# A change to a kernel

A Trainium2 kernel in Tile for eight cores. Each change is traced through the code before it is run; then its result is given, and at the end why.

## The reference

~~~python
import numpy as np
import jax
import jax.numpy as jnp
def _softmax(x, axis=-1):
    return jax.nn.softmax(x, axis=axis)
def _gelu(x):
    return jax.nn.gelu(x, approximate=True)
def _silu(x):
    return jax.nn.silu(x)
def _sigmoid(x):
    return jax.nn.sigmoid(x)
def _layernorm(x, axis=-1, eps=1e-05):
    m = jnp.mean(x, axis=axis, keepdims=True)
    v = jnp.var(x, axis=axis, keepdims=True)
    return (x - m) / jnp.sqrt(v + eps)
def _scatter_add(tgt, idx, src, axis=0):
    return tgt.at[idx].add(src)
def _segment_sum(src, seg, n):
    return jax.ops.segment_sum(src, seg, n)
kernel_name = 'mk_seq_preln_d1_jaxref_r4_85e362'
def setup_float32(seed: int=0):
    np.random.seed(seed)
    _w = jnp.asarray
    def _L0_attn_setup():
        import jax, jax.numpy as jnp
        import numpy as np
        B, S, D, H = (2, 512, 256, 16)
        HD = D // H
        key = jax.random.key(0)
        ks = jax.random.split(key, 5)
        return {'x': jax.random.normal(ks[0], (B, S, D), dtype=jnp.float32), 'qkv_w': jax.random.normal(ks[1], (3 * D, D), dtype=jnp.float32) * (1.0 / np.sqrt(D)), 'qkv_b': jax.random.normal(ks[2], (3 * D,), dtype=jnp.float32) * 0.02, 'proj_w': jax.random.normal(ks[3], (D, D), dtype=jnp.float32) * (1.0 / np.sqrt(D)), 'proj_b': jax.random.normal(ks[4], (D,), dtype=jnp.float32) * 0.02}
    _L0_attn_in = _L0_attn_setup()
    def _L0_ffn_setup():
        import jax, jax.numpy as jnp
        import numpy as np
        FP8_MAX = 448.0
        key = jax.random.key(0)
        k_x, k_w, k_b = jax.random.split(key, 3)
        B, S, IN, OUT = (4, 2048, 256, 256)
        x = jax.random.normal(k_x, (B, S, IN), dtype=jnp.float32)
        w_fp32 = jax.random.normal(k_w, (OUT, IN), dtype=jnp.float32)
        weight_fp8 = w_fp32.astype(jnp.float8_e4m3fn).astype(jnp.float32)
        bias = jax.random.normal(k_b, (OUT,), dtype=jnp.float32)
        input_scale = jnp.ones((1,), dtype=jnp.float32)
        weight_scale = jnp.ones((1,), dtype=jnp.float32)
        return {'x': x, 'weight_fp8': weight_fp8, 'bias': bias, 'input_scale': input_scale, 'weight_scale': weight_scale}
    _L0_ffn_in = _L0_ffn_setup()
    _d = {'L0_attn_x': _L0_attn_in['x'], 'L0_attn_qkv_w': _L0_attn_in['qkv_w'], 'L0_attn_qkv_b': _L0_attn_in['qkv_b'], 'L0_attn_proj_w': _L0_attn_in['proj_w'], 'L0_attn_proj_b': _L0_attn_in['proj_b'], 'L0_ffn_weight_fp8': _L0_ffn_in['weight_fp8'], 'L0_ffn_bias': _L0_ffn_in['bias'], 'L0_ffn_input_scale': _L0_ffn_in['input_scale'], 'L0_ffn_weight_scale': _L0_ffn_in['weight_scale']}
    _x0 = _d['L0_attn_x']
    _d['L0_attn_x'] = jax.random.normal(jax.random.fold_in(jax.random.key(0), 1), (16, 512, 256), dtype=_x0.dtype)
    del _x0
    return _d
def reference_float32(L0_attn_x, L0_attn_qkv_w, L0_attn_qkv_b, L0_attn_proj_w, L0_attn_proj_b, L0_ffn_weight_fp8, L0_ffn_bias, L0_ffn_input_scale, L0_ffn_weight_scale):
    def _L0_attn_ref(x, qkv_w, qkv_b, proj_w, proj_b):
        import jax, jax.numpy as jnp
        import numpy as np
        B, S, D, H = (2, 512, 256, 16)
        HD = D // H
        b, s, d = x.shape
        qkv = jnp.einsum('bsd,ed->bse', x, qkv_w) + qkv_b
        qkv = qkv.reshape(b, s, 3, H, HD)
        q = jnp.transpose(qkv[:, :, 0], (0, 2, 1, 3))
        k = jnp.transpose(qkv[:, :, 1], (0, 2, 1, 3))
        v = jnp.transpose(qkv[:, :, 2], (0, 2, 1, 3))
        scale = 1.0 / jnp.sqrt(jnp.asarray(HD, dtype=x.dtype))
        scores = jnp.einsum('bhqe,bhke->bhqk', q, k) * scale
        attn = jax.nn.softmax(scores, axis=-1)
        out = jnp.einsum('bhqk,bhke->bhqe', attn, v)
        out = jnp.transpose(out, (0, 2, 1, 3)).reshape(b, s, d)
        out = jnp.einsum('bsd,ed->bse', out, proj_w) + proj_b
        return out
    def _L0_ffn_ref(x, weight_fp8, bias, input_scale, weight_scale):
        import jax, jax.numpy as jnp
        import numpy as np
        FP8_MAX = 448.0
        x_q = jnp.clip(x / input_scale, -FP8_MAX, FP8_MAX)
        x_dq = x_q.astype(jnp.float8_e4m3fn).astype(x.dtype) * input_scale
        w_dq = weight_fp8 * weight_scale
        out = jnp.einsum('bsi,oi->bso', x_dq, w_dq) + bias
        return out
    x = L0_attn_x
    x = x + _L0_attn_ref(_layernorm(x, axis=-1), L0_attn_qkv_w, L0_attn_qkv_b, L0_attn_proj_w, L0_attn_proj_b)
    x = x + _L0_ffn_ref(_layernorm(x, axis=-1), L0_ffn_weight_fp8, L0_ffn_bias, L0_ffn_input_scale, L0_ffn_weight_scale)
    return x
_drawn_inputs = setup_float32
def setup_float32(seed=0):
    import zlib
    import numpy as np
    out = dict(_drawn_inputs(seed))
    spreads = {}
    factors = {}
    for name, (base, spread) in spreads.items():
        noise = np.random.default_rng([zlib.crc32(name.encode()), seed]).standard_normal(out[name].shape)
        drawn = base * np.exp(spread * noise) if base else spread * noise
        out[name] = jnp.asarray(drawn.astype(out[name].dtype))
    for name, factor in factors.items():
        out[name] = (out[name] * factor).astype(out[name].dtype)
    return out
def setup_inputs():
    return {k: jnp.asarray(v).astype(jnp.bfloat16) for k, v in setup_float32(0).items()}
def reference(**inputs):
    out = reference_float32(**{k: v.astype(jnp.float32) for k, v in inputs.items()})
    return jax.tree.map(lambda v: v.astype(jnp.bfloat16), out)
~~~

## The kernel

This version passes the check below.

~~~python
from contextlib import ExitStack
import numpy as np
import concourse.bass as bass
from concourse import mybir
from concourse.masks import make_identity
F32 = mybir.dt.float32
I32 = mybir.dt.int32
BF16 = mybir.dt.bfloat16
ALU = mybir.AluOpType
ACTF = mybir.ActivationFunctionType
P = 128
S = 512
D = 256
H = 16
NB = 2
NT = S // P
GROUPS = [list(range(8))]
CHUNKS = [(0, 0, 2), (0, 2, 2), (1, 0, 2), (1, 2, 1), (1, 3, 1)]
def input_shard_spec():
    return {"L0_attn_x": (("core_a", "core_b", "hbm"), None, None)}
def kernel(tc, ins, outs):
    nc = tc.nc
    eng = mybir.EngineType
    with ExitStack() as es:
        const = es.enter_context(tc.sbuf_pool(name="const", bufs=1))
        every = [const.tile([P, 8, nq * D], BF16, name=f"every{c}") for c, (_, _, nq) in enumerate(CHUNKS)]
        cc = es.enter_context(
            tc.collective(replica_groups=GROUPS, shared_outs=[e[:] for e in every], sems=len(CHUNKS) + 1)
        )
        es.enter_context(tc.manual_schedule(engines={eng.PE, eng.Activation, eng.DVE, eng.Pool}))
        body(tc, nc, es, const, ins, outs[0], every, cc)
def body(tc, nc, es, const, ins, out, every, cc):
    work = es.enter_context(tc.sbuf_pool(name="work", bufs=2))
    small = es.enter_context(tc.sbuf_pool(name="small", bufs=4))
    ptp = es.enter_context(tc.sbuf_pool(name="ptp", bufs=8))
    psS = es.enter_context(tc.psum_pool(name="psS", bufs=3))
    psO = es.enter_context(tc.psum_pool(name="psO", bufs=1))
    psM = es.enter_context(tc.psum_pool(name="psM", bufs=1))
    x_d = ins["L0_attn_x"]
    bt = const.tile([P, P], BF16, name="bt")
    wqT = const.tile([P, 2, 4, 4, 32], BF16, name="wqT")
    nc.gpsimd.memset(wqT[:, 0, 0, 0, 0:2], 0.0)
    zeros = const.tile([P, S], BF16, name="zeros")
    nc.gpsimd.memset(zeros[:, 0:2], 0.0)
    nc.vector.memset(zeros[:], 0.0)
    nc.vector.memset(wqT[:], 0.0)
    nc.gpsimd.memset(bt[:], 0.0)
    x_sb = [const.tile([P, NT, D], BF16, name=f"x{b}") for b in range(NB)]
    wqkv = const.tile([P, 6, D], BF16, name="wqkv")
    wp = const.tile([P, 2, D], BF16, name="wp")
    wf = const.tile([P, 2, D], BF16, name="wf")
    w_d = ins["L0_attn_qkv_w"].rearrange("(c p) d -> p c d", p=P)
    xr = [x_d[b].rearrange("(p t) d -> p t d", p=P) for b in range(NB)]
    qb = ins["L0_attn_qkv_b"]
    nc.sync.dma_start(out=x_sb[0][:, 0:2, :], in_=xr[0][:, 0:2, :])
    nc.scalar.dma_start(out=wqkv[:, 0:4:2, :], in_=w_d[:, 0:4:2, :])
    nc.sync.dma_start(out=wqkv[:, 1:4:2, :], in_=w_d[:, 1:4:2, :])
    nc.sync.dma_start(out=x_sb[0][:, 2:4, :], in_=xr[0][:, 2:4, :])
    nc.sync.dma_start(out=wqkv[:, 4:6, :], in_=w_d[:, 4:6, :])
    for par in range(2):
        nc.sync.dma_start(
            out=bt[par:4:2, :].rearrange("G (i e) -> G i e", i=4)[:, :, 16 * par : 16 * par + 16],
            in_=qb[0:D].rearrange("(G i q e) -> q G i e", G=2, i=4, q=2)[par],
        )
    nc.sync.dma_start(out=bt[32:36, :], in_=qb[D : 3 * D].rearrange("(k p) -> k p", p=P))
    nc.sync.dma_start(out=wp[:], in_=ins["L0_attn_proj_w"].rearrange("(c p) d -> p c d", p=P))
    nc.sync.dma_start(out=wf[:], in_=ins["L0_ffn_weight_fp8"].rearrange("(c p) d -> p c d", p=P))
    pb_row = const.tile([1, 2, D], BF16, name="pb_row")
    nc.sync.dma_start(out=pb_row[:, 0, :], in_=ins["L0_attn_proj_b"].rearrange("(o d) -> o d", o=1))
    nc.sync.dma_start(out=pb_row[:, 1, :], in_=ins["L0_ffn_bias"].rearrange("(o d) -> o d", o=1))
    sc_in = const.tile([P, 2], BF16, name="sc_in")
    for i, n in enumerate(("L0_ffn_input_scale", "L0_ffn_weight_scale")):
        nc.sync.dma_start(out=sc_in[:, i : i + 1], in_=ins[n].rearrange("(o d) -> o d", o=1).to_broadcast([P, 1]))
    nc.sync.dma_start(out=x_sb[1][:], in_=xr[1])
    ident = const.tile([P, P], BF16, name="ident")
    make_identity(nc, ident[:])
    nhalf = const.tile([P, 8], F32, name="nhalf")
    nc.gpsimd.memset(nhalf[:], -0.5)
    ones = const.tile([P, P], BF16, name="ones")
    nc.gpsimd.memset(ones[:], 1.0)
    vaug = [const.tile([P, NT, H, 32], BF16, name=f"vaug{b}") for b in range(NB)]
    wkT = const.tile([P, 2, D], BF16, name="wkT")
    wvT = const.tile([P, 2, D], BF16, name="wvT")
    wpT = const.tile([P, 2, D], BF16, name="wpT")
    wfT = const.tile([P, 2, D], BF16, name="wfT")
    qT = [const.tile([P, 4, S], BF16, name=f"qT{b}") for b in range(NB)]
    kT = [const.tile([P, 2, S], BF16, name=f"kT{b}") for b in range(NB)]
    xn = [const.tile([P, NT, D], BF16, name=f"xn{b}") for b in range(NB)]
    xnT = [const.tile([P, 2, S], BF16, name=f"xnT{b}") for b in range(NB)]
    xb = [const.tile([P, NT, D], F32, name=f"xb{b}") for b in range(NB)]
    A = [const.tile([P, NT, D], BF16, name=f"A{b}") for b in range(NB)]
    R = const.tile([P, NB, NT, 4, 4], F32, name="R")
    bqk = const.tile([P, 36], F32, name="bqk")
    bv = const.tile([P, 2], BF16, name="bv")
    bias_bc = const.tile([P, 2, D], F32, name="bias_bc")
    cs = const.tile([P, 1], F32, name="cs")
    rin = const.tile([P, 1], F32, name="rin")
    cs_abs = const.tile([P, 1], F32, name="cs_abs")
    is2 = const.tile([P, 2], F32, name="is2")
    def ps(pool, tag, shape, dt=F32):
        return pool.tile(shape, dt, name=tag, tag=tag)
    def norm_stats(srcs, mv):
        sts = [small.tile([P, 6], F32, name="st") for _ in srcs]
        for st, s in zip(sts, srcs):
            nc.vector.bn_stats(out=st[:], in_=s)
        for i, st in enumerate(sts):
            nc.vector.bn_aggr(out=mv[:, i, :], in_=st[:])
    def rstd(mv, rs, n):
        nc.gpsimd.tensor_scalar(out=rs, in0=mv[:, :, 1], scalar1=1.0, scalar2=1e-5, op0=ALU.mult, op1=ALU.add)
        nc.gpsimd.tensor_tensor(out=rs, in0=rs, in1=nhalf[:, :n], op=ALU.pow)
    mv0 = [const.tile([P, 2, 2], F32, name=f"mv0_{i}") for i in range(4)]
    rs0 = [const.tile([P, 2], F32, name=f"rs0_{i}") for i in range(4)]
    def ln_stats(b, hf):
        i = 2 * b + hf
        norm_stats([x_sb[b][:, 2 * hf + u, :] for u in range(2)], mv0[i])
        rstd(mv0[i], rs0[i][:], 2)
    def ln_norm(b, hf):
        i = 2 * b + hf
        for u in range(2):
            nc.vector.tensor_scalar(
                out=xn[b][:, 2 * hf + u, :], in0=x_sb[b][:, 2 * hf + u, :], scalar1=mv0[i][:, u, 0:1],
                scalar2=rs0[i][:, u : u + 1], op0=ALU.subtract, op1=ALU.mult,
            )
    def ln_norm_pool(b, hf):
        i = 2 * b + hf
        nm = const.tile([P, 2], F32, name=f"nm{i}")
        nc.gpsimd.tensor_tensor(out=nm[:], in0=mv0[i][:, :, 0], in1=rs0[i][:], op=ALU.mult)
        nc.gpsimd.tensor_scalar(out=nm[:], in0=nm[:], scalar1=-1.0, scalar2=0.0, op0=ALU.mult, op1=ALU.add)
        for u in range(2):
            nc.gpsimd.tensor_scalar(
                out=xn[b][:, 2 * hf + u, :], in0=x_sb[b][:, 2 * hf + u, :], scalar1=rs0[i][:, u : u + 1],
                scalar2=nm[:, u : u + 1], op0=ALU.mult, op1=ALU.add,
            )
    def ln_T(b, ts, pool, tag):
        pt = ps(pool, tag, [P, 2, len(ts) * P], BF16)
        for u, t in enumerate(ts):
            for k in range(2):
                nc.tensor.transpose(pt[:, k, u * P : (u + 1) * P], xn[b][:, t, k * P : (k + 1) * P], ident[:])
        nc.vector.tensor_copy(xnT[b][:, :, ts[0] * P : (ts[-1] + 1) * P], pt[:])
    def proj_mm(dst, b, w, c0, n):
        kind, g = w
        for k in range(2):
            lhsT = wqT[:, k, g].rearrange("p i e -> p (i e)") if kind == "q" else wkT[:, k, g * P : (g + 1) * P]
            nc.tensor.matmul(
                dst, lhsT=lhsT, rhs=xnT[b][:, k, c0 : c0 + n], start=(k == 0), stop=(k == 1), skip_group_check=True
            )
    def proj_dst(b, w, c0, n):
        kind, g = w
        return (qT if kind == "q" else kT)[b][:, g, c0 : c0 + n], (bqk[:, g : g + 1] if kind == "q" else bqk[:, 32 + g : 33 + g])
    def qk(b, items):
        pq = ps(psM, "m", [P, S])
        o = 0
        for w, c0, n in items:
            proj_mm(pq[:, o : o + n], b, w, c0, n)
            o += n
        (k0, g0), c0, n = items[0]
        if len(items) == 2 and items[1][0] == (k0, g0 + 1) and k0 == "q":
            nc.vector.tensor_tensor(
                out=qT[b][:, g0 : g0 + 2, c0 : c0 + n], in0=pq[:].rearrange("p (g n) -> p g n", g=2),
                in1=bqk[:, g0 : g0 + 2].unsqueeze(2).to_broadcast([P, 2, n]), op=ALU.add,
            )
            return
        o = 0
        for w, c0, n in items:
            dst, bias = proj_dst(b, w, c0, n)
            nc.vector.tensor_scalar_add(dst, pq[:, o : o + n], bias)
            o += n
    def vproj(b, hf):
        vproj_evac(b, hf, vproj_mm(b, hf, psM, "m"))
    def vproj_mm(b, hf, pool, tag):
        pv = ps(pool, tag, [P, 2, D])
        for u in range(2):
            for k in range(2):
                t = 2 * hf + u
                nc.tensor.matmul(
                    pv[:, u, :], lhsT=xnT[b][:, k, t * P : (t + 1) * P], rhs=wvT[:, k, :], start=(k == 0),
                    stop=(k == 1), skip_group_check=True,
                )
        return pv
    def vproj_evac(b, hf, pv):
        nc.vector.tensor_copy(
            vaug[b][:, 2 * hf : 2 * hf + 2, :, 0:16], pv[:].rearrange("p t (h i) -> p t h i", i=16)
        )
    def w_T(pt, w, cs_):
        for k in range(2):
            for i, c in enumerate(cs_):
                nc.tensor.transpose(pt[:, k, i, :], w[:, c, k * P : (k + 1) * P], ident[:])
    def wpf_T():
        pt = ps(psM, "m", [P, 2, 2, 2, P], BF16)
        w_T(pt[:, 0], wp, (0, 1))
        w_T(pt[:, 1], wf, (0, 1))
        for i, wT in enumerate((wpT, wfT)):
            nc.vector.tensor_copy(wT[:].rearrange("p k e -> p (k e)"), pt[:, i].rearrange("p k c e -> p (k c e)"))
    rows = const.tile([1, 2, D], BF16, name="rows")
    rhi = const.tile([1, D], F32, name="rhi")
    def bias_rows():
        pv = ps(psM, "m", [1, D])
        for k in range(2):
            nc.tensor.matmul(pv[:], lhsT=bv[:, k : k + 1], rhs=wpT[:, k, :], start=(k == 0), stop=(k == 1))
        nc.vector.tensor_add(rhi[:], pv[:], pb_row[:, 0, :])
        nc.vector.tensor_copy(rows[:, 0, :], rhi[:])
        nc.vector.tensor_sub(rows[:, 1, :], rhi[:], rows[:, 0, :])
        sin32 = const.tile([P, 1], F32, name="sin32")
        nc.vector.tensor_copy(sin32[:], sc_in[:, 0:1])
        nc.vector.tensor_mul(cs[:], sc_in[:, 0:1], sc_in[:, 1:2])
        nc.vector.reciprocal(rin[:], sin32[:])
        isneg = const.tile([P, 1], F32, name="isneg")
        nc.vector.tensor_scalar(out=isneg[:], in0=sin32[:], scalar1=0.0, scalar2=-2.0, op0=ALU.is_lt, op1=ALU.mult)
        nc.vector.tensor_scalar_add(isneg[:], isneg[:], 1.0)
        nc.vector.tensor_mul(cs_abs[:], cs[:], isneg[:])
        nc.vector.tensor_mul(is2[:, 0:1], sin32[:], sin32[:])
        nc.vector.tensor_scalar_mul(is2[:, 1:2], is2[:, 0:1], 1e-5)
    def bias_all():
        pb = ps(psM, "m", [P, 2, D])
        for i, (lo, hi) in enumerate(((rows[:, 0, :], rows[:, 1, :]), (pb_row[:, 1, :], None))):
            nc.tensor.matmul(pb[:, i, :], lhsT=ones[0:1, :], rhs=lo, start=True, stop=hi is None, skip_group_check=True)
            if hi is not None:
                nc.tensor.matmul(pb[:, i, :], lhsT=ones[0:1, :], rhs=hi, start=False, stop=True, skip_group_check=True)
        nc.vector.tensor_copy(bias_bc[:], pb[:])
        add_bias(0)
    def add_bias(b):
        nc.gpsimd.tensor_tensor(
            out=xb[b][:], in0=x_sb[b][:], in1=bias_bc[:, 0:1, :].to_broadcast([P, NT, D]), op=ALU.add
        )
    rounds = []
    for c, (b, q0, nq) in enumerate(CHUNKS):
        kn = 4 // nq
        for g in range(4):
            for k0 in range(0, NT, kn):
                rounds.append((c, b, q0, nq, g, list(range(k0, k0 + kn))))
    NR = len(rounds)
    s_tiles, p_tiles = {}, {}
    o_tile = [None]
    warm_cols = {r: (256, 256) for r in (19, 20, 22, 24, 25, 26, 27, 28, 29, 30)}
    def scores(r):
        c, b, q0, nq, g, kts = rounds[r]
        ts = [ps(psS, "s", [P, 2, len(kts), nq * P]) for _ in range(2)]
        s_tiles[r] = ts
        for ki, kt in enumerate(kts):
            for j in range(4):
                nc.tensor.matmul(
                    ts[j // 2][:, j % 2, ki, :], lhsT=kT[b][32 * j : 32 * j + 32, g // 2, kt * P : (kt + 1) * P],
                    rhs=qT[b][32 * j : 32 * j + 32, g, q0 * P : (q0 + nq) * P], start=True, stop=True,
                    skip_group_check=True,
                )
    def exps(r):
        p_tiles[r] = []
        for t in s_tiles.pop(r):
            pT = ptp.tile(list(t.shape), BF16, name="pT", tag="pT")
            nc.scalar.activation(pT[:], t[:], ACTF.Exp, scale=0.25)
            p_tiles[r].append(pT)
    def pv(r):
        c, b, q0, nq, g, kts = rounds[r]
        ng = 4 if nq == 1 else 1
        if kts[0] == 0 and g % ng == 0:
            o = ps(psO, "o", [P, nq, ng, 4, 32])
            o_tile[0] = o
            nc.tensor.matmul(
                o[:].rearrange("p a g b c -> p (a g b c)"), lhsT=zeros[:, 0:P], rhs=zeros[:, 0 : nq * ng * P],
                start=True, stop=False, skip_group_check=True,
            )
        o = o_tile[0]
        for n in warm_cols.get(r, ()):
            nc.tensor.matmul(
                o[:].rearrange("p a g b c -> p (a g b c)")[:, 0:n], lhsT=zeros[:, 0:P], rhs=zeros[:, 0:n],
                start=False, stop=False, skip_group_check=True,
            )
        pts = p_tiles.pop(r)
        for j in range(4):
            for ki, kt in enumerate(kts):
                for q in range(nq):
                    nc.tensor.matmul(
                        o[:, q, g % ng, j, :], lhsT=pts[j // 2][:, j % 2, ki, q * P : (q + 1) * P],
                        rhs=vaug[b][:, kt, 8 * (g // 2) + 2 * j + g % 2, :], start=False, stop=(kt == NT - 1),
                        skip_group_check=True,
                    )
        if kts[-1] != NT - 1 or g % ng != ng - 1:
            return
        if ng == 1:
            rr = R[:, b, q0 : q0 + nq, g, :]
            nc.vector.reciprocal(rr, o[:, :, 0, :, 16])
            nc.vector.tensor_tensor(
                out=A[b][:, q0 : q0 + nq, P * (g // 2) : P * (g // 2) + P].rearrange(
                    "p t (j s i) -> p t j s i", s=2, i=16
                )[:, :, :, g % 2, :],
                in0=o[:, :, 0, :, 0:16], in1=rr.unsqueeze(3).to_broadcast([P, nq, 4, 16]), op=ALU.mult,
            )
        else:
            rr = R[:, b, q0, :, :]
            nc.vector.reciprocal(rr, o[:, 0, :, :, 16])
            for G in range(2):
                nc.vector.tensor_tensor(
                    out=A[b][:, q0, P * G : P * G + P].rearrange("p (j s i) -> p s j i", s=2, i=16),
                    in0=o[:, 0, 2 * G : 2 * G + 2, :, 0:16],
                    in1=rr[:, 2 * G : 2 * G + 2, :].unsqueeze(3).to_broadcast([P, 2, 4, 16]), op=ALU.mult,
                )
    def send(c, res, parts):
        b, q0, nq = CHUNKS[c]
        dst = out.rearrange("(r b) (p t) d -> b p r t d", b=NB, p=P)[b][:, :, q0 : q0 + nq, :]
        dst = dst.rearrange("p r t d -> p r (t d)")
        sems = [cc.sems[c + i] for i in range(len(parts))]
        for (p0, p1), sem in zip(parts, sems):
            inc = cc.remote_dma_broadcast_einops(
                every[c][p0:p1], res[p0:p1], remote_sem=sem, repeat="R p f -> S p R f"
            )
            cc.wait_inc(sem, inc, acquire=[every[c][p0:p1]])
        for p0, p1 in parts:
            nc.sync.dma_start(out=dst[p0:p1], in_=every[c][p0:p1])
    def post(c):
        b, q0, nq = CHUNKS[c]
        n = nq * P
        aT = work.tile([P, 2, n], BF16, name=f"aT{nq}")
        x1 = work.tile([P, nq, D], F32, name=f"x1{nq}")
        x1b = work.tile([P, nq, D], F32, name=f"x1b{nq}")
        y = work.tile([P, nq, D], F32, name=f"y{nq}")
        cc_ = work.tile([P, nq, D], F32, name=f"c{nq}")
        xq = work.tile([P, nq, D], BF16, name=f"xq{nq}")
        xqT = work.tile([P, 2, n], BF16, name=f"xqT{nq}")
        res = const.tile([P, nq, D], BF16, name=f"res{c}")
        def transposes(src, t0):
            pt = ps(psM, "m", [P, 2, n], BF16)
            for u in range(nq):
                for k in range(2):
                    nc.tensor.transpose(pt[:, k, u * P : (u + 1) * P], src[:, t0 + u, k * P : (k + 1) * P], ident[:])
            return pt
        def linear(lT, wT):
            pp = ps(psM, "m", [P, nq, D])
            for u in range(nq):
                for k in range(2):
                    nc.tensor.matmul(
                        pp[:, u, :], lhsT=lT[:, k, u * P : (u + 1) * P], rhs=wT[:, k, :], start=(k == 0),
                        stop=(k == 1), skip_group_check=True,
                    )
            return pp
        def s1():
            pt = transposes(A[b], q0)
            nc.vector.tensor_copy(aT[:], pt[:])
        mv = small.tile([P, nq, 2], F32, name=f"mv{nq}")
        rs = small.tile([P, nq], F32, name=f"rs{nq}")
        rs2 = small.tile([P, nq], F32, name=f"rsb{nq}")
        def s2():
            pp = linear(aT, wpT)
            nc.vector.tensor_add(x1[:], pp[:], xb[b][:, q0 : q0 + nq, :])
        def s2b():
            norm_stats([x1[:, u, :] for u in range(nq)], mv)
            rstd(mv, rs[:], nq)
            nc.gpsimd.tensor_tensor(out=rs2[:], in0=rs[:], in1=rin[:].to_broadcast([P, nq]), op=ALU.mult)
        def s3():
            for u in range(nq):
                nc.vector.tensor_scalar(
                    out=y[:, u, :], in0=x1[:, u, :], scalar1=mv[:, u, 0:1], scalar2=rs2[:, u : u + 1],
                    op0=ALU.subtract, op1=ALU.mult,
                )
        def s3b():
            nc.vector.tensor_scalar(
                out=cc_[:].bitcast(I32), in0=y[:].bitcast(I32), scalar1=0x7F800000, scalar2=0x00400000,
                op0=ALU.bitwise_and, op1=ALU.bitwise_or,
            )
            nc.vector.tensor_scalar(
                out=cc_[:], in0=cc_[:], scalar1=1.5 * 2.0**-6, scalar2=2.0**20, op0=ALU.max, op1=ALU.mult
            )
        def s4():
            for u in range(nq):
                e = nc.gpsimd if u == 1 else nc.vector
                e.tensor_tensor(out=y[:, u, :], in0=y[:, u, :], in1=cc_[:, u, :], op=ALU.add)
                e.tensor_tensor(out=xq[:, u, :], in0=y[:, u, :], in1=cc_[:, u, :], op=ALU.subtract)
        def s4b():
            nc.gpsimd.tensor_tensor(
                out=x1b[:], in0=x1[:], in1=bias_bc[:, 1:2, :].to_broadcast([P, nq, D]), op=ALU.add
            )
        def s5():
            pt = transposes(xq, 0)
            nc.vector.tensor_scalar(out=xqT[:], in0=pt[:], scalar1=448.0, scalar2=-448.0, op0=ALU.min, op1=ALU.max)
        def s6():
            pp = linear(xqT, wfT)
            nc.vector.scalar_tensor_tensor(
                out=res[:], in0=pp[:], scalar=cs[:], in1=x1b[:], op0=ALU.mult, op1=ALU.add
            )
            send(c, res[:].rearrange("p t d -> p (t d)"), [(0, P)])
        return [s1, s2, s2b, s3, s3b, s4, s4b, s5, s6]
    def post_last(c, between):
        b, q0, nq = CHUNKS[c]
        aT = work.tile([P, 2, P], BF16, name="aTl")
        x1 = const.tile([P, D], F32, name="x1l")
        x1b = const.tile([P, D], F32, name="x1bl")
        y = const.tile([P, D], F32, name="yl")
        c1 = const.tile([P, D], F32, name="cl")
        xq = const.tile([P, D], BF16, name="xql")
        xqT = const.tile([P, 2, P], BF16, name="xqTl")
        res = const.tile([P, D], BF16, name="resl")
        mv = small.tile([P, 1, 2], F32, name="mvl")
        sd = small.tile([P, 1], F32, name="sdl")
        pp = ps(psS, "s", [P, D])
        def residual():
            nc.tensor.matmul(pp[:], lhsT=ident[:], rhs=x_sb[b][:, q0, :], start=True, stop=False, skip_group_check=True)
            for i in range(2):
                nc.tensor.matmul(
                    pp[:], lhsT=ones[0:1, :], rhs=rows[:, i, :], start=False, stop=False, skip_group_check=True
                )
        def rest():
            for k in range(2):
                pt = ps(psS, "s", [P, P], BF16) if k == 0 else ps(psM, "m", [P, P], BF16)
                nc.tensor.transpose(pt[:], A[b][:, q0, k * P : (k + 1) * P], ident[:])
                if k == 0:
                    nc.scalar.copy(aT[:, k, :], pt[:])
                else:
                    nc.vector.tensor_copy(aT[:, k, :], pt[:])
            for k in range(2):
                nc.tensor.matmul(
                    pp[:], lhsT=aT[:, k, :], rhs=wpT[:, k, :], start=False, stop=(k == 1), skip_group_check=True
                )
            norm_stats([pp[:]], mv)
            nc.scalar.copy(x1[:], pp[:])
            nc.scalar.activation(sd[:], mv[:, 0, 1:2], ACTF.Sqrt, bias=is2[:, 1:2], scale=is2[:, 0:1])
            nc.gpsimd.tensor_tensor(out=x1b[:], in0=x1[:], in1=bias_bc[:, 1, :], op=ALU.add)
            between()
            nc.vector.reciprocal(sd[:], sd[:])
            hs = [slice(0, P), slice(P, D)]
            for h in hs:
                nc.vector.tensor_scalar(
                    out=y[:, h], in0=x1[:, h], scalar1=mv[:, 0, 0:1], scalar2=sd[:], op0=ALU.subtract, op1=ALU.mult
                )
            for h in hs:
                nc.vector.tensor_scalar(
                    out=c1[:, h].bitcast(I32), in0=y[:, h].bitcast(I32), scalar1=0x7F800000, scalar2=0x00400000,
                    op0=ALU.bitwise_and, op1=ALU.bitwise_or,
                )
            for h in hs:
                nc.vector.tensor_scalar(
                    out=c1[:, h], in0=c1[:, h], scalar1=1.5 * 2.0**-6, scalar2=2.0**20, op0=ALU.max, op1=ALU.mult
                )
            for h in hs:
                nc.vector.tensor_add(y[:, h], y[:, h], c1[:, h])
            for h in hs:
                nc.vector.tensor_sub(xq[:, h], y[:, h], c1[:, h])
            for k, h in enumerate(hs):
                pt = ps(psS, "s", [P, P], BF16) if k == 0 else ps(psM, "m", [P, P], BF16)
                nc.tensor.transpose(pt[:], xq[:, h], ident[:])
                nc.vector.tensor_scalar(
                    out=xqT[:, k, :], in0=pt[:], scalar1=448.0, scalar2=-448.0, op0=ALU.min, op1=ALU.max
                )
            pf = ps(psS, "s", [P, D])
            for k in range(2):
                nc.tensor.matmul(
                    pf[:], lhsT=xqT[:, k, :], rhs=wfT[:, k, :], start=(k == 0), stop=(k == 1), skip_group_check=True
                )
            nc.vector.scalar_tensor_tensor(
                out=res[:], in0=pf[:], scalar=cs_abs[:], in1=x1b[:], op0=ALU.mult, op1=ALU.add
            )
            send(c, res[:], [(0, 64), (64, P)])
        return residual, rest
    def warm(n):
        w = ps(psO, "o", [P, S])
        for _ in range(n):
            nc.tensor.matmul(w[:], lhsT=zeros[:, 0:P], rhs=zeros[:], start=True, stop=True, skip_group_check=True)
    warm(3)
    for G in range(2):
        pt = ps(psS, "s", [P, 2, 2, P], BF16)
        w_T(pt, wqkv, (G, 2 + G))
        for par in range(2):
            nc.scalar.copy(
                wqT[:, :, 2 * G + par, :, 16 * par : 16 * par + 16],
                pt[:, :, 0, :].rearrange("p k (i s e) -> p k i s e", i=4, s=2)[:, :, :, par, :],
            )
        nc.scalar.copy(wkT[:, :, G * P : (G + 1) * P], pt[:, :, 1, :])
    ln_stats(0, 0)
    ln_stats(0, 1)
    for b in range(NB):
        nc.gpsimd.memset(vaug[b][:], 1.0)
    ln_norm(0, 0)
    pt = ps(psS, "s", [P, 2, 2, P], BF16)
    warm(1)
    w_T(pt, wqkv, (4, 5))
    warm(1)
    nc.scalar.copy(wvT[:].rearrange("p k e -> p (k e)"), pt[:].rearrange("p k c e -> p (k c e)"))
    pbt = ps(psO, "o", [P, 36], BF16)
    nc.tensor.transpose(pbt[:], bt[0:36, :], ident[0:36, 0:36])
    nc.scalar.copy(bqk[:], pbt[:])
    nc.scalar.copy(bv[:], pbt[:, 34:36])
    ln_T(0, (0, 1), psM, "m")
    ln_norm(0, 1)
    pk = ps(psS, "s", [P, S])
    pq = ps(psS, "s", [P, S])
    proj_mm(pk[:, 0:D], 0, ("k", 0), 0, D)
    proj_mm(pq[:, 0:D], 0, ("q", 0), 0, D)
    dst, bias = proj_dst(0, ("k", 0), 0, D)
    nc.scalar.activation(dst, pk[:, 0:D], ACTF.Identity, bias=bias)
    dst, bias = proj_dst(0, ("q", 0), 0, D)
    nc.vector.tensor_scalar_add(dst, pq[:, 0:D], bias)
    ln_T(0, (2, 3), psM, "m")
    pv01 = vproj_mm(0, 0, psO, "o")
    vproj_evac(0, 0, pv01)
    scores(0)
    def f(fn, *args):
        return lambda: fn(*args)
    q, k = (lambda g: ("q", g)), (lambda g: ("k", g))
    fill = {r: [] for r in range(NR + 40)}
    tail = {r: [] for r in range(NR + 40)}
    pre = {0: [f(qk, 0, [(k(0), D, D), (q(1), 0, D)])]}
    fill[0] += [f(qk, 0, [(k(1), 0, S)])]
    tail[0] += [f(warm, 1)]
    fill[1] += [f(vproj, 0, 1)]
    fill[2] += [f(qk, 0, [(q(2), 0, D), (q(3), 0, D)])]
    fill[3] += [f(qk, 0, [(q(0), D, D), (q(1), D, D)])]
    fill[4] += [f(qk, 0, [(q(2), D, D), (q(3), D, D)])]
    fill[5] += [wpf_T]
    fill[6] += [bias_rows]
    fill[7] += [bias_all]
    tail[3] += [f(ln_stats, 1, 0)]
    tail[4] += [f(ln_norm_pool, 1, 0)]
    tail[5] += [f(ln_stats, 1, 1)]
    tail[6] += [f(ln_norm_pool, 1, 1)]
    tail[8] += [f(ln_T, 1, (0, 1, 2, 3), psM, "m")]
    fill[11] += [f(qk, 1, [(k(0), 0, S)])]
    fill[12] += [f(qk, 1, [(q(0), 0, D), (q(1), 0, D)])]
    fill[13] += [f(vproj, 1, 0)]
    fill[14] += [f(qk, 1, [(k(1), 0, S)])]
    fill[15] += [f(qk, 1, [(q(2), 0, D), (q(3), 0, D)])]
    tail[17] += [f(add_bias, 1)]
    fill[18] += [f(vproj, 1, 1)]
    fill[22] += [f(qk, 1, [(q(0), D, D), (q(1), D, D)])]
    fill[24] += [f(qk, 1, [(q(2), D, D), (q(3), D, D)])]
    def place(c, spots):
        for (lst, r), fn in reversed(list(zip(spots, post(c)))):
            lst[r].insert(0, fn)
    F, T = fill, tail
    place(0, [(F, 9), (F, 10), (T, 10), (T, 12), (T, 13), (T, 14), (T, 14), (F, 16), (F, 17)])
    place(1, [(T, 16), (T, 18), (T, 18), (T, 20), (T, 21), (T, 22), (T, 22), (T, 23), (F, 26)])
    place(2, [(T, 24), (F, 25), (T, 25), (T, 26), (T, 27), (T, 27), (T, 29), (F, 28), (F, 30)])
    place(3, [(T, 28), (F, 29), (T, 29), (T, 30), (T, 30), (T, 30), (T, 30), (T, 31), (T, 32)])
    for r in range(NR):
        exps(r)
        for fn in pre.get(r, []):
            fn()
        if r + 1 < NR:
            scores(r + 1)
        for fn in fill[r]:
            fn()
        if r > 0:
            pv(r - 1)
        for fn in tail[r]:
            fn()
    residual, rest = post_last(len(CHUNKS) - 1, lambda: [fn() for fn in fill[NR] + tail[NR]])
    residual()
    pv(NR - 1)
    rest()
~~~

## The check

Each version is built for the chip and then run in the instruction-level simulator with its race detector on. The run must end, and the outputs must be finite and agree with the reference within bounds. A version can fail by a data race, a semaphore race, a deadlock, NaN or inf, wrong values, a read of memory that it has not written, or a refusal by the build. The simulator fills memory that was never written with NaN and refuses most reads of bytes that still belong to an earlier tile. Tile gives a tile its slot at its first write; tiles of one tag take their slots in the order in which the code first writes them, while other ready work may be reordered; a deadlock over slots is found when the kernel is built.

## Change 1, to the kernel above

~~~diff
--- before.py
+++ after.py
@@ -15,7 +15,7 @@
 NB = 2
 NT = S // P
 GROUPS = [list(range(8))]
-CHUNKS = [(0, 0, 2), (0, 2, 2), (1, 0, 2), (1, 2, 1), (1, 3, 1)]
+CHUNKS = [(0, 0, 2), (0, 2, 2), (1, 0, 1), (1, 1, 1), (1, 2, 1), (1, 3, 1)]
 def input_shard_spec():
     return {"L0_attn_x": (("core_a", "core_b", "hbm"), None, None)}
 def kernel(tc, ins, outs):
@@ -231,7 +231,7 @@
     NR = len(rounds)
     s_tiles, p_tiles = {}, {}
     o_tile = [None]
-    warm_cols = {r: (256, 256) for r in (19, 20, 22, 24, 25, 26, 27, 28, 29, 30)}
+    warm_cols = {r: (256, 256) for r in range(19, 31)}
     def scores(r):
         c, b, q0, nq, g, kts = rounds[r]
         ts = [ps(psS, "s", [P, 2, len(kts), nq * P]) for _ in range(2)]
@@ -517,17 +517,18 @@
     fill[14] += [f(qk, 1, [(k(1), 0, S)])]
     fill[15] += [f(qk, 1, [(q(2), 0, D), (q(3), 0, D)])]
     tail[17] += [f(add_bias, 1)]
-    fill[18] += [f(vproj, 1, 1)]
+    fill[17] += [f(vproj, 1, 1)]
     fill[22] += [f(qk, 1, [(q(0), D, D), (q(1), D, D)])]
     fill[24] += [f(qk, 1, [(q(2), D, D), (q(3), D, D)])]
     def place(c, spots):
         for (lst, r), fn in reversed(list(zip(spots, post(c)))):
             lst[r].insert(0, fn)
     F, T = fill, tail
-    place(0, [(F, 9), (F, 10), (T, 10), (T, 12), (T, 13), (T, 14), (T, 14), (F, 16), (F, 17)])
-    place(1, [(T, 16), (T, 18), (T, 18), (T, 20), (T, 21), (T, 22), (T, 22), (T, 23), (F, 26)])
-    place(2, [(T, 24), (F, 25), (T, 25), (T, 26), (T, 27), (T, 27), (T, 29), (F, 28), (F, 30)])
-    place(3, [(T, 28), (F, 29), (T, 29), (T, 30), (T, 30), (T, 30), (T, 30), (T, 31), (T, 32)])
+    place(0, [(F, 9), (F, 10), (T, 10), (T, 12), (T, 13), (T, 14), (T, 14), (F, 16), (F, 18)])
+    place(1, [(T, 16), (T, 18), (T, 18), (T, 20), (T, 20), (T, 21), (T, 21), (T, 22), (F, 23)])
+    place(2, [(T, 20), (F, 21), (T, 21), (T, 22), (T, 22), (T, 22), (T, 22), (T, 23), (T, 25)])
+    place(3, [(T, 24), (F, 25), (T, 25), (T, 26), (T, 26), (T, 26), (T, 26), (F, 27), (F, 28)])
+    place(4, [(T, 28), (F, 29), (T, 29), (T, 30), (T, 30), (T, 30), (T, 30), (T, 32), (T, 32)])
     for r in range(NR):
         exps(r)
         for fn in pre.get(r, []):
@@ -540,6 +541,8 @@
             pv(r - 1)
         for fn in tail[r]:
             fn()
+    root = const.tile([P, 1], F32, name="root")
+    nc.scalar.activation(root[:], is2[:, 0:1], ACTF.Sqrt)
     residual, rest = post_last(len(CHUNKS) - 1, lambda: [fn() for fn in fill[NR] + tail[NR]])
     residual()
     pv(NR - 1)
~~~

### Trace

1. Hunks in order.
- `CHUNKS`: chunk (1,0,2) splits into (1,0,1) and (1,1,1). This touches `every`, the `sems` count, `rounds`, the `post` shapes and `res{c}`.
- `warm_cols`: now 19..30, which adds 21 and 23. It touches the psO bank.
- `fill[17]`: `vproj(1, 1)` moves one round earlier, touching psM and `vaug[1]`.
- `place`: new spots for posts 0 to 3 and a fifth for post 4. It touches psM and the work and small tags.
- After the loop: new tile `root` and a Sqrt activation reading `is2[:, 0:1]`.

2. Round table. Chunks 0 and 1 have nq=2, kn=2, 8 rounds each: 0-7 and 8-15. Chunks 2 to 5 have nq=1, kn=4, 4 rounds each: 16-19, 20-23, 24-27, 28-31. NR = 32, as before, so the round numbers in `fill` and `tail` still span the loop. Chunk 2 formerly held 16-23, so the data needs of 16..23 have changed.

3. Are q and k ready for the new rounds? `scores(r+1)` runs in trip r before `fill[r]`.
- `scores(16)` in trip 15 reads `kT[1]` group 0, all four key tiles, and `qT[1]` g=0 columns 0:128. `fill[11]` wrote k(0) 0:512 and `fill[12]` wrote q(0), q(1) 0:256.
- `scores(18)` in trip 17 has g=2. It needs k(1), from `fill[14]`, and q(2), from `fill[15]`.
- `scores(20)` reads columns 128:256, inside the same writes.
- `scores(24)` in trip 23 reads columns 256:384 of g=0, written by `fill[22]`. `scores(26)` in trip 25 reads g=2, written by `fill[24]`.
Every read follows its writer in the code.

4. Are the values ready? `pv(16)` runs in trip 17 and now takes kt 0..3, where it took 0..1 before. `vaug[1]` halves come from `fill[13]` and `vproj(1, 1)`. Left at 18, the second half would come after the read. At `fill[17]` it precedes `if r > 0: pv(r - 1)` in the same trip. Its input `xnT[1]` is complete at `tail[8]`. The moved line closes this.

5. Scores banks. For nq=1 the tile is [P,2,4,128] fp32 = 4096 bytes, the same two banks as [P,2,2,256]. psS uses 3×2 banks, psO 1 and psM 1: 8 in all. Row tiles j=0..3 could collide if two shared a bank. The slice `ts[j // 2][:, j % 2, ki, :]` gives each j 4×128 = 512 columns, one whole bank, so each row tile has its own bank. The Trainium skill's PSUM page warns of different row tiles in one bank at once; that does not occur.

6. The o tile. For nq=1, ng=4: [P,1,4,4,32] = 512 fp32, one bank. `pv(16)` has kts[0]=0 and g%4=0, so it takes a new tile and starts it with the zeros matmul over `zeros[:, 0:512]`; `pv(17..19)` accumulate into disjoint g columns. At g=3 the `else` branch reads it: `R[:, 1, q0, :, :]` is [P,4,4] against `o[:, 0, :, :, 16]`, also [P,4,4]. `A[1][:, q0, ...]` is written for q0=0, then 1. `pv(20)` in trip 21 takes the single slot after those reads; DVE has no dependence on the new tile before them, so no cycle forms.

7. Warm matmuls at 21 and 23. They add zeros into columns 0:256 with `start=False`, after the opening matmul of `pv(20)`, so the bits are set and zero is added to finished g=0 and g=1 columns. `zeros` is finite, and the only DVE read of the tile follows `pv(23)`. At r=20 the new tile is opened first and warmed after. Values do not change.

8. Posts against their inputs.
- Post 0: s5 `F,16`, s6 `F,18`; x1b from T14. In order.
- Post 1: chunk complete at `pv(15)`, trip 16; s1 T16 follows pv. Then s2, s2b T18, s3, s3b T20, s4, s4b T21, s5 T22, s6 F23.
- Post 2: `pv(19)` in trip 20, s1 T20 after it; s2 F21 reads `xb[1][:, 0:1]`, produced by `add_bias` in T17; s5 T23, s6 T25.
- Post 3: `pv(23)` in trip 24, s1 T24, s6 F28.
- Post 4: `pv(27)` in trip 28, s1 T28, s4b T30, s5 and s6 in tail[32].
Reversed insertion at the front keeps s-order inside one list.

9. Do the 2-slot work tags stall? Tags with nq=2 now serve chunks 0 and 1 only. Tags with nq=1 serve chunks 2, 3 and 4, so chunk 4 reuses chunk 2's slots. Chunk 4 first writes `aT1` at T28, and chunk 2's last access of anything is s6 at T25. No wait points forward. `st`, `mv1`, `rs1`, `rsb1` have four slots and also suffice.

10. Does s5 of post 4 inside `between()` tangle with `rest`? When it runs, psM's last tile is the k=1 transpose, read by `nc.vector.tensor_copy(aT[:, k, :], pt[:])` before `norm_stats`. PE then transposes `xq`, DVE clamps, PE runs `linear`, DVE writes `res`. Each step takes the single slot after the previous reader, and the later k=1 transpose of `rest` takes it last. psS holds pp in one slot; s5 and s6 do not use psS. This is a straight chain.

11. Shapes with nq=1: `rstd` gets `nhalf[:, :1]`, `s4` uses only DVE as u=0, and `send` slices `q0 : q0 + 1`. All are expressible with `every[c]` of [P,8,256]. The output ranges q 0, 1, 2, 3 of b=1 partition it exactly.

12. Semaphores. `sems=len(CHUNKS) + 1` = 7. Posts use `cc.sems[0..4]`, one part each; the last uses `cc.sems[5]` and `cc.sems[6]`. No index is shared, so no wait can be met by another chunk's increment. The sends stay in chunk order. How the collective issues the broadcast is not printed; every core runs the same order.

13. Space. `every` remains 2×8192 + 4×4096 = 32768 bytes; `res0..4` sum to 2×1024 + 3×512 = 3584, as before. `root` adds one small tile.

14. `root`. `is2[:, 0:1]` is written on DVE in `bias_rows`, trip 6; the operand is fp32 [P,1] in SBUF, legal for ACT. Nobody reads `root`. No Exp follows it; the later ACT work is `copy` and the Sqrt of `sd`. The value is a square, so Sqrt stays finite.

15. Weighing. The riskiest new access is `pv(16)` reading `vaug[1]` tiles 2 and 3; `fill[17] += [f(vproj, 1, 1)]` precedes it in trip 17. The next is slot reuse by post 4, separated by T25 against T28. No fault was found; the remaining risk sits in the unprinted collective code. The version is expected to pass.

Verdict before the run: it passes the check (chance of passing: 91 in 100).

### Result

The version passed the check.

## Why change 1 passed

A near version gave wrong values:

~~~text
AssertionError: relative error 9.394180e-02 > 2e-2
assert 0.09394179684752342 < 0.02
~~~

From that version to this one:

~~~diff
--- before.py
+++ after.py
@@ -518,5 +518,5 @@
     fill[15] += [f(qk, 1, [(q(2), 0, D), (q(3), 0, D)])]
     tail[17] += [f(add_bias, 1)]
-    fill[18] += [f(vproj, 1, 1)]
+    fill[17] += [f(vproj, 1, 1)]
     fill[22] += [f(qk, 1, [(q(0), D, D), (q(1), D, D)])]
     fill[24] += [f(qk, 1, [(q(2), D, D), (q(3), D, D)])]
@@ -525,5 +525,5 @@
             lst[r].insert(0, fn)
     F, T = fill, tail
-    place(0, [(F, 9), (F, 10), (T, 10), (T, 12), (T, 13), (T, 14), (T, 14), (F, 16), (F, 17)])
+    place(0, [(F, 9), (F, 10), (T, 10), (T, 12), (T, 13), (T, 14), (T, 14), (F, 16), (F, 18)])
     place(1, [(T, 16), (T, 18), (T, 18), (T, 20), (T, 20), (T, 21), (T, 21), (T, 22), (F, 23)])
     place(2, [(T, 20), (F, 21), (T, 21), (T, 22), (T, 22), (T, 22), (T, 22), (T, 23), (T, 25)])
~~~

Chunk (1,0,2) ran with kn = 2, so round 16 used key tiles 0 and 1, and round 17 used tiles 2 and 3. As (1,0,1) it has kn = 4, so `pv(16)` reads `vaug[1]` for all four key tiles. It runs in trip 17, after `fill[17]`. The line `fill[17] += [f(vproj, 1, 1)]` therefore puts the write of tiles 2 and 3 before that read.

The near version had `fill[18]`, after the read. Tile orders accesses by the order in the code, so the late write was simply a write after a read. No uninitialised read appears, because `nc.gpsimd.memset(vaug[b][:], 1.0)` had filled the tile. Heads 0, 2, 4 and 6 of query tile 0, batch 1, would then mix ones in place of V for keys in tiles 2 and 3. That gives finite wrong values, consistent with `relative error 9.394180e-02 > 2e-2`. The message names no tensor, but the code order forces this fault. The other differing line only moves `s6` of post 0 from trip 17 to trip 18, and its inputs are ready in both, so it changes no value. `pv(17)` runs in trip 18, after `fill[18]`, and was unaffected.

In the kernel before the change, `pv(17)` was the first to read tiles 2 and 3 of `vaug[1]`, in trip 18 after `fill[18]`; that protected the old line. The deciding rule comes from the code's order.

On a chip. No chip run of this version is shown, and a pass in the simulator leaves that open.

The trace in hindsight. Step 4 decided it: it found the wider read of `pv(16)`, named the moved `vproj` as its cure, and said that 18 would be too late, which the near run bears out.

Step 7 is false in two places. "finished g=0 and g=1 columns": at round 21 only g=0 is finished, since the warm matmuls precede the g=1 matmuls of `pv(21)`. "the only DVE read of the tile": after `pv(23)` there are three, one `reciprocal` and two `tensor_tensor`. Adding zeros still changes no value.

The doubt about the unprinted collective code in step 12 is settled for the simulator by the pass.

To carry over. When a change to chunk sizes alters how many key tiles one round covers, recompute the first round that reads each late-written tile and check that its writer precedes it in the code, especially where a memset would hide a missing write.
